# A change to a kernel

A Trainium2 kernel in raw Bass. Each change is traced through the code before it is run; then its result is given, and at the end why.

## The inputs

From the reference program:

~~~python
kernel_name = 'mk_gnn_resnorm_d4_gnn_r8_f0e264'
~~~

The reference program's inputs, by name, type and shape:

~~~text
x: float32 [1024, 512]
src: int32 [17408]
dst: int32 [17408]
edge_attr_32: float32 [17408, 32]
edge_attr_4: float32 [17408, 4]
edge_weight: float32 [17408]
L0_gnn_W_gcn: float32 [2, 512, 512]
L0_gnn_b_gcn: float32 [2, 512]
L0_gnn_W_mlp: float32 [2, 512, 512]
L0_gnn_b_mlp: float32 [2, 512]
L1_gnn_Ws: float32 [8, 512, 64]
L1_gnn_Wb: float32 [8, 64]
L1_gnn_a_w: float32 [8, 128]
L1_gnn_a_b: float32 [8]
L2_gnn_W_pre0: float32 [128, 128]
L2_gnn_b_pre0: float32 [128]
L2_gnn_W_pre1: float32 [128, 128]
L2_gnn_W_nd0: float32 [128, 128]
L2_gnn_b_nd0: float32 [128]
L2_gnn_W_nd1: float32 [128, 128]
L2_gnn_W_g1: float32 [256, 256]
L2_gnn_b_g1: float32 [256]
L2_gnn_W_g2: float32 [256, 256]
L2_gnn_b_g2: float32 [256]
L2_gnn_W_f1: float32 [32, 32]
L2_gnn_W_f2: float32 [32, 512]
L2_gnn_W_s1: float32 [384, 32]
L2_gnn_W_s2: float32 [32, 512]
L2_gnn_W_o0: float32 [128, 128]
L2_gnn_b_o0: float32 [128]
L2_gnn_W_o1: float32 [128, 128]
L3_gnn_wc: float32 [512, 512]
L3_gnn_wn: float32 [512, 512]
L3_gnn_bias: float32 [512]
~~~

## The kernel

This version passes the check below. Parts that the changes do not touch are left out, as marked.

~~~python
from contextlib import ExitStack
import concourse.bass as bass
from concourse import mybir
F32 = mybir.dt.float32
BF16 = mybir.dt.bfloat16
I32 = mybir.dt.int32
I16 = mybir.dt.int16
ALU = mybir.AluOpType
ACT = mybir.ActivationFunctionType
AX = mybir.AxisListType.X
P = 128
N = 1024
NB = N // P
D = 512
FB = D // P
E = 17408
TE = E // P
SUP = 256
TPS = SUP // P
# ... lines 20 to 25 stand in the diff
MUL = 128
BIG = 1e30
EPS = 1e-5
class Core:
    pass
def sbuf(c, name, shape, dtype=F32, stack=None):
    return (stack or c.stack).enter_context(c.nc.sbuf_tensor(name, shape, dtype))
def psum(c, name, shape, stack, dtype=F32):
    return stack.enter_context(c.nc.psum_tensor(name, shape, dtype))
def semaphore(c, name):
    got = c.semaphores.enter_context(c.nc.semaphore(name))
    c.used.append(got)
    return got
def clear_semaphores(c):
# ... lines 40 to 46 stand in the diff
def chained(engine, finished):
    count, before, mark, size = [0], [0], [0], [0]
    def chain(instruction):
        instruction.then_inc(finished, 1)
        count[0] += 1
        engine.wait_ge(finished, before[0] + count[0])
    def turn(i, per):
        before[0], mark[0], size[0] = i * per, count[0], per
    def close(turns):
        assert count[0] - mark[0] == size[0], (count[0] - mark[0], size[0])
        before[0], count[0] = 0, mark[0] + turns * size[0]
    return chain, turn, close
def constants(c):
    nc = c.nc
    c.iota_node = sbuf(c, "iota_node", [P, N], I16)
    c.iota_row = sbuf(c, "iota_row", [P, P], BF16)
    c.iota_tile = sbuf(c, "iota_tile", [P, T], BF16)
    c.iota_sup = sbuf(c, "iota_sup", [P, S], F32)
    c.iota_col = sbuf(c, "iota_col", [P, 1])
    c.ident = sbuf(c, "ident", [P, P])
    c.before = sbuf(c, "before", [P, P])
    c.ones = sbuf(c, "ones", [P, P])
    made = semaphore(c, "constants_made")
    with nc.Block() as block:
        @block.gpsimd
        def _(pool):
            chain, _, _ = chained(pool, made)
# ... lines 74 to 78 left out
            chain(nc.gpsimd.iota(c.iota_sup[:], [[1, S]], base=0, channel_multiplier=0,
# ... lines 80 to 89 left out
def order_edges(c):
# ... lines 91 to 93 left out
    c.block_of_sup = sbuf(c, "block_of_sup", [P, S], F32)
    c.block_reg = sbuf(c, "block_reg", [P, S], I32)
    loaded, loaded_attr, step, placed, attrs_in = (semaphore(c, n) for n in (
        "edges_loaded", "attributes_loaded", "order_step", "edges_placed", "attributes_copied"))
    rows_out, sums_ready, hot_ready, hot_used, perm_ready = (semaphore(c, n) for n in (
        "records_out", "prefix_ready", "places_hot", "places_hot_used", "rows_ready"))
    totals_ready, zero_made, row_numbers = semaphore(c, "totals_ready"), semaphore(c, "zero_made"), semaphore(c, "row_numbers")
    with ExitStack() as stack:
# ... lines 102 to 105 left out
        weight = sb("weight", [P, TE])
# ... lines 107 to 127 left out
        hot_low = sb("hot_low", [P, 2, GT, P], BF16)
        hot_row = sb("hot_row", [P, 2, GT, 2, T], BF16)
        zero = sb("zero", [P, 2 * T], BF16)
        row_f = sb("row_f", [P, T])
        sup_ge = sb("sup_ge", [P, S])
        counts_ps = psum(c, "counts_ps", [P, 2 * NB], stack)
        perm_ps = psum(c, "perm_ps", [P, 2 * T], stack)
        with nc.Block() as block:
            @block.sync
            def _(sp):
                sp.dma_start(ends[:, 0, :], c.ins["src"].rearrange("(p t) -> p t", p=P)).then_inc(loaded, 16)
                sp.dma_start(ends[:, 1, :], c.ins["dst"].rearrange("(p t) -> p t", p=P)).then_inc(loaded, 16)
                sp.dma_start(weight[:], c.ins["edge_weight"].rearrange("(p t) -> p t", p=P)).then_inc(loaded_attr, 16)
# ... lines 141 to 148 left out
            def _(act):
# ... lines 150 to 153 left out
                nc.scalar.copy(record[:, :, R_SH:R_SH + 4], attr4[:]).then_inc(attrs_in, 1)
                nc.scalar.copy(record[:, :, R_W], weight[:]).then_inc(attrs_in, 1)
# ... lines 156 to 161 left out
            def _(dve):
                nc.vector.memset(dummy[:], 0.0).then_inc(zero_made, 1)
                nc.vector.memset(zero[:], 0.0).then_inc(zero_made, 1)
                chain, _, _ = chained(dve, step)
# ... lines 166 to 177 left out
                dve.wait_ge(sums_ready, 1)
# ... lines 179 to 202 left out
                with dve.Fori(0, TE // GT) as i:
                    half = i % 2
                    dve.wait_ge(hot_used, i + 1)
                    for g in range(GT):
                        t = i * GT + g
                        nc.vector.tensor_scalar(hot_low[:, bass.ds(half, 1), g, :], c.iota_row[:],
                                                low[:, bass.ds(t, 1)], None, ALU.is_equal)
                        nc.vector.tensor_scalar(hot_row[:, bass.ds(half, 1), g, 0, :], c.iota_tile[:],
                                                high[:, bass.ds(t, 1)], row_high[:, bass.ds(t, 1)],
                                                ALU.is_equal, ALU.mult)
                        last = nc.vector.tensor_scalar(hot_row[:, bass.ds(half, 1), g, 1, :], c.iota_tile[:],
                                                       high[:, bass.ds(t, 1)], row_low[:, bass.ds(t, 1)],
# ... lines 215 to 227 left out
            def _(pe):
                pe.wait_ge(totals_ready, 1)
                nc.tensor.matmul(counts_ps[:, 0:NB], c.before[:], totals[:], start=True, stop=True)
                nc.tensor.matmul(counts_ps[:, NB:2 * NB], c.ones[:], totals[:], start=True, stop=True) \
                    .then_inc(sums_ready, 1)
                pe.wait_ge(zero_made, 2)
                nc.tensor.matmul(perm_ps[:], zero[:, 0:P], zero[:], start=True, stop=False).then_inc(hot_used, 2)
                with pe.Fori(0, TE // GT) as i:
                    pe.wait_ge(hot_ready, i + 1)
                    half = i % 2
                    for g in range(GT):
                        last = nc.tensor.matmul(perm_ps[:], hot_low[:, bass.ds(half, 1), g, :],
                                                hot_row[:, bass.ds(half, 1), g, :, :], start=False, stop=False)
                    last.then_inc(hot_used, 1)
                nc.tensor.matmul(perm_ps[:], zero[:, 0:P], zero[:], start=False, stop=True).then_inc(perm_ready, 1)
def build_adjacency(c):
    nc = c.nc
    turns = T // GT
    sups = GT // TPS
    c.recs = sbuf(c, "recs", [P, T, REC])
    c.i_local = sbuf(c, "i_local", [P, T])
    c.num_t = sbuf(c, "num_t", [P, NB, N])
    cleared, row_copied, copied, step, onehots, parts, built, added = (semaphore(c, n) for n in (
# ... lines 251 to 257 stand in the diff
        sb = lambda name, shape, dtype=F32: sbuf(c, name, shape, dtype, stack)
        slots = sb("record_slots", [P, GT, REC])
        row_slots = sb("row_slots", [P, GT], I32)
        w_part = sb("w_part", [P, 3, 2, GT])
        w_rest = sb("w_rest", [P, GT])
        hot_j = sb("hot_j", [P, GT, N], BF16)
        hot_i = sb("hot_i", [P, GT, 4, P], BF16)
        built_ps = [psum(c, f"built_ps{b}", [P, NB, 2, P], stack) for b in range(2)]
        with nc.Block() as block:
            @block.gpsimd
            def _(pool):
                nc.gpsimd.memset(c.adj_t[:], 0.0).then_inc(cleared, 1)
                nc.gpsimd.memset(c.num_t[:], 0.0).then_inc(cleared, 1)
                with pool.Fori(0, turns) as i:
                    for g in range(GT):
                        pool.wait_ge(slot_free, i * GT + (g + 1))
                        nc.gpsimd.tensor_copy(row_slots[:, g:g + 1], c.row_of_place[:, bass.ds(i * GT + g, 1)]) \
                            .then_inc(row_copied, 1)
                        pool.wait_ge(row_copied, i * GT + (g + 1))
                        pool.sem_inc(row_seen, 1)
                        nc.gpsimd.indirect_dma_start(
                            slots[:, g, :], None, c.rows[:, :],
                            bass.IndirectOffsetOnAxis(ap=row_slots[:, g:g + 1], axis=0)).then_inc(arrived[g], 16)
            @block.scalar
            def _(act):
                def copy_records(i):
                    for g in range(GT):
                        act.wait_ge(arrived[g], i * 16 + 16)
                        nc.scalar.copy(c.recs[:, bass.ds(i * GT + g, 1), :], slots[:, g:g + 1, :]) \
                            .then_inc(copied, 1)
                        act.wait_ge(copied, i * GT + (g + 1))
                        act.sem_inc(slot_free, 1)
                def weigh(i):
                    for s in range(sups):
                        act.wait_ge(onehots, i * sups + (s + 1))
                        for t in range(TPS * s, TPS * s + TPS):
                            for part, at in enumerate((0, 2, 3)):
                                last = nc.scalar.activation(hot_i[:, t, at, :], hot_i[:, t, 1, :], ACT.Copy,
                                                            scale=w_part[:, part, 0, t:t + 1])
                        last.then_inc(parts, 1)
                act.sem_inc(slot_free, GT)
                copy_records(0)
                with act.Fori(0, turns - 1) as i:
                    copy_records(i + 1)
                    weigh(i)
                weigh(turns - 1)
            @block.vector
            def _(dve):
                chain, turn, close = chained(dve, step)
                def split_weights(i):
                    dve.wait_ge(copied, i * GT + GT)
                    rec = c.recs[:, bass.ds(i * GT, GT), :]
# ... lines 310 to 316 left out
                    chain(nc.vector.scalar_tensor_tensor(
                        c.i_local[:, bass.ds(i * GT, GT)].rearrange("p (s k) -> p s k", k=TPS),
                        c.block_of_sup[:, bass.ds(i * sups, sups)].unsqueeze(2).to_broadcast([P, sups, TPS]),
                        -float(P), rec[:, :, R_I].rearrange("p (s k) -> p s k", k=TPS), ALU.mult, ALU.add))
                def one_hot(i, s):
                    t0 = TPS * s
                    nc.vector.tensor_tensor(
                        hot_i[:, t0:t0 + TPS, 1, :], c.iota_row[:].unsqueeze(1).to_broadcast([P, TPS, P]),
                        c.i_local[:, bass.ds(i * GT + t0, TPS)].unsqueeze(2).to_broadcast([P, TPS, P]), ALU.is_equal)
                    for t in range(t0, t0 + TPS):
                        last = nc.vector.tensor_scalar(hot_j[:, t, :], c.iota_node[:],
                                                       c.recs[:, bass.ds(i * GT + t, 1), R_J], None, ALU.is_equal)
                    last.then_inc(onehots, 1)
                def add_block(i, s):
                    k = dve.value_load(c.block_reg[0:1, bass.ds(i * sups + s, 1)], min_val=0, max_val=NB - 1)
                    dve.wait_ge(built, i * sups + (s + 1))
                    for n, m in enumerate((c.adj_t, c.num_t)):
                        to = m[:, :, bass.ds(k * P, P)]
                        ins = nc.vector.tensor_tensor(to, to, built_ps[s % 2][:, :, n, :], ALU.add)
                        chain(ins)
                    dve.sem_inc(added, 1)
                dve.wait_ge(cleared, 2)
                dve.sem_inc(added, 2)
                split_weights(0)
                for s in range(sups):
                    one_hot(0, s)
                with dve.Fori(0, turns - 1) as i:
                    turn(i, 5 + 2 * sups)
# ... lines 345 to 347 left out
                    one_hot(i + 1, 0)
                    for s in range(1, sups):
                        add_block(i, s)
                        one_hot(i + 1, s)
# ... lines 352 to 355 left out
            def _(pe):
                with pe.Fori(0, turns) as i:
                    for s in range(sups):
                        pe.wait_ge(onehots, i * sups + (s + 1))
                        pe.wait_ge(parts, i * sups + (s + 1))
                        pe.wait_ge(added, i * sups + (s + 1))
# ... lines 362 to 371 left out
def layer_norm(c, name, stack):
# ... lines 373 to 376 left out
    measured, variance_ready, root_ready = (
        semaphore(c, f"{what}_{name}") for what in ("blocks_measured", "variance_ready", "roots_ready"))
# ... lines 379 to 383 left out
    def scale(dve, chain, y, out):
# ... lines 385 to 396 left out
    return measure, root, scale, measured
def gcn(c):
    nc = c.nc
    layers = 2
    loaded, deg_ready, safe_ready, root_ready, scaled, agg_ready, agg_out, lin_ready, lin_out, mlp_ready, h_ready, \
        step, lin_free = (semaphore(c, n) for n in (
# ... lines 403 to 405 left out
    with ExitStack() as stack:
# ... lines 407 to 419 left out
        measure, root, scale, measured = layer_norm(c, "gcn", stack)
# ... lines 421 to 423 left out
        with nc.Block() as block:
# ... lines 425 to 437 left out
            def _(pe):
# ... lines 439 to 447 left out
                for l in range(layers):
                    n = l * 2 * FB
                    for f in range(FB):
                        for half in range(2):
# ... lines 452 to 454 left out
                            for b in range(NB):
                                pe.wait_ge(scaled, l * NB + b + 1)
# ... lines 457 to 499 left out
            def _(dve):
                chain, _, _ = chained(dve, step)
# ... lines 502 to 510 left out
                for b in range(NB):
                    nc.vector.tensor_scalar(hs[:, b, :], c.x[:, b, :], root_p[:, b:b + 1], None, ALU.mult) \
                        .then_inc(scaled, 1)
                for l in range(layers):
# ... lines 515 to 520 left out
                    for b in range(NB):
# ... lines 522 to 527 left out
                        if l + 1 < layers:
                            nc.vector.tensor_scalar(hs[:, b, :], h[:, b % 4, :], root_p[:, b:b + 1], None, ALU.mult) \
                                .then_inc(scaled, 1)
# ... lines 531 to 533 left out
                scale(dve, chain, lambda b: c.x[:, b, :], lambda b: c.x[:, b, :])
def gat(c):
# ... lines 536 to 542 left out
    (loaded, copied, turned, turned_out, wx_ready, wx_out, prod_ready, reduced, set_up, lnready, cnt_ready, cnt_out,
     mask_t_made, diag_s, s_bcast, maxed, scores_done, step, diag_ready, bc_ready, bc_out, low_ready, scored,
     masked_dve, masked_pool, probs_ready, probs_used, heads_out, zero_made, pool_step, neg_ready, log_in,
     log_ready) = (semaphore(c, "gat_" + n) for n in (
         "loaded", "copied", "turned", "turned_out", "wx_ready", "wx_out", "products_ready", "reduced", "set_up",
         "logs_added", "counts_turned", "counts_out", "mask_t_made", "diag_s", "s_broadcast", "maxed",
         "scores_done", "step", "diag_ready", "broadcast", "broadcast_out", "low_slope", "scored", "masked_dve",
         "masked_pool", "probs_ready", "probs_used", "heads_out", "zero_made", "pool_step", "nonedges",
         "log_in", "log_ready"))
    with ExitStack() as outer:
# ... lines 553 to 562 left out
        measure, root, scale, measured = layer_norm(c, "gat", outer)
        with ExitStack() as stack, nc.Block() as block:
# ... lines 565 to 663 left out
            def _(dve):
                chain, _, _ = chained(dve, step)
# ... lines 666 to 689 left out
                for h in range(HEADS):
                    dve.wait_ge(s_bcast, 2 * h + 2)
                    for b in range(NB):
                        dve.wait_ge(maxed, h * NB + b) if h + b else None
                        nc.vector.tensor_tensor_reduce(out=junk, in0=s_ps[h % 2][:], in1=mask_t[:, b, :], scale=1.0,
# ... lines 695 to 704 left out
        with ExitStack() as stack, nc.Block() as block:
# ... lines 706 to 717 left out
            def _(pool):
                def diagonals(i, h):
                    for u in range(4):
                        pool.wait_ge(bc_ready, i * 8 + (4 * h + u + 1))
                        nc.gpsimd.tensor_tensor(
                            diag[:, u, :, :], c.ident[:].unsqueeze(1).to_broadcast([P, 4, P]),
                            arg[:, u // 2, bass.ds(i * 2 + h, 1), 4 * (u % 2):4 * (u % 2) + 4]
# ... lines 725 to 736 left out
                with pool.Fori(0, turns - 1) as i:
# ... lines 738 to 740 left out
            def _(pe):
                pe.sem_inc(bc_ready, 4)
# ... lines 743 to 747 left out
                def pair(i, ends=False):
                    for h in range(2):
# ... lines 750 to 753 left out
                        for b in range(NB):
                            pe.wait_ge(probs_ready, i * PAIR + (NB * h + b + SLOTS + 1))
                            for j in range(NB):
                                at = (j % 4) * (DH + 1)
                                last = nc.tensor.matmul(pv_ps[h][:, j // 4, at:at + DH + 1],
                                                        prob[:, b % SLOTS, j * P:j * P + P],
                                                        wx[:, b, bass.ds(i * 2 + h, 1), :],
# ... lines 761 to 766 left out
                with pe.Fori(0, turns - 1) as i:
# ... lines 768 to 770 left out
            def _(act):
# ... lines 772 to 776 left out
                def low_slope(i, n):
# ... lines 778 to 780 left out
                    nc.scalar.activation(low[:, b % SLOTS, :], args[:, h % 2, 1, :], ACT.Identity,
                                         bias=s_low[:, bass.ds(i * 2 + h, 1), b]).then_inc(low_ready, 1)
# ... lines 783 to 799 left out
                act.sem_inc(bc_out, 2)
                act.sem_inc(probs_ready, SLOTS)
                act.sem_inc(probs_used, SLOTS)
# ... lines 803 to 806 left out
                with act.Fori(0, turns - 1) as i:
# ... lines 808 to 811 left out
            def _(dve):
                chain, turn, close = chained(dve, pool_step)
                dve.sem_inc(scored, SCORED0)
                dve.sem_inc(heads_out, 2)
                def make_score(i, n):
# ... lines 817 to 819 left out
                    nc.vector.scalar_tensor_tensor(score[:, b % SLOTS, :], args[:, h, 0, :],
                                                   s_i[:, bass.ds(i * 2 + h, 1), b], low[:, b % SLOTS, :],
# ... lines 822 to 827 left out
                def divide(i, h):
# ... lines 829 to 836 left out
                    to = c.x[:, :, bass.ds(i * (2 * DH) + h * DH, DH)]
# ... lines 838 to 841 left out
                        if n % NB and (n - 1) % NB in ON_DVE:
                            mask(i, n - 1)
                        if n == NB + 2:
                            dve.wait_ge(probs_used, i * PAIR + (NB + SLOTS))
                            divide(i, 0)
                        if n % NB == NB - 1 and NB - 1 in ON_DVE:
                            mask(i, n)
                    dve.wait_ge(probs_used, i * PAIR + (PAIR + SLOTS))
                    divide(i, 1)
                with dve.Fori(0, turns) as i:
                    turn(i, 6)
                    pair(i)
                close(turns)
                for b in range(NB):
                    measure(b, c.x[:, b, :])
                scale(dve, chain, lambda b: c.x[:, b, :], lambda b: c.x[:, b, :])
HID = 32
# ... lines 859 to 876 stand in the diff
            if u - lag < S:
                stage(u - lag, (u - lag) % UNROLL, (u - lag) // UNROLL)
def interaction(c):
    nc = c.nc
    with ExitStack() as stack:
        c.far = nc.dram_tensor("far_rows", [N, FAR], F32, kind="Internal").ap()
        c.local_rows = nc.dram_tensor("local_rows", [T * P], F32, kind="Internal").ap()
        c.table = sbuf(c, "table", [P, NB, ROW], F32, stack)
        c.w_o = sbuf(c, "w_o", [P, 2, MUL], F32, stack)
        c.b_o = sbuf(c, "b_o", [P, MUL], F32, stack)
        c.w_s1 = sbuf(c, "w_s1", [P, 3, HID], F32, stack)
        c.w_f1 = sbuf(c, "w_f1", [HID, HID], F32, stack)
        c.w_2 = sbuf(c, "w_2", [2 * HID, 4 * MUL], F32, stack)
        interaction_nodes(c)
        c.sums = sbuf(c, "sums", [P, NB, D], F32, stack)
        interaction_edges(c)
        interaction_out(c)
def interaction_nodes(c):
    nc = c.nc
    (loaded, turned, turned_out, step, square_ready, norm_ready, g1_ready, g1_out, act_ready, hid_ready, g2_ready,
     g_ready, xg_ready, p0_ready, p0_out, near_ready, near_out, self_ready, table_ready, stored, exp_ready) = (
        semaphore(c, "node_" + n) for n in (
            "loaded", "turned", "turned_out", "step", "square_ready", "norm_ready", "g1_ready", "g1_out",
            "neg_bias", "hidden_ready", "g2_ready", "g_ready", "gated", "p0_ready", "p0_out", "near_ready",
            "near_out", "self_ready", "table_ready", "stored", "exp_ready"))
    places_turned, places_out = semaphore(c, "places_turned"), semaphore(c, "places_out")
    with ExitStack() as stack, nc.Block() as block:
        sb = lambda name, shape, dtype=F32: sbuf(c, name, shape, dtype, stack)
        tile_rows = sb("tile_rows", [P, 2, P])
        w_pre = sb("w_pre", [P, 2, MUL])
        w_nd = sb("w_nd", [P, 2, MUL])
        w_g = sb("w_g", [P, 2, 2, 2 * MUL])
# ... lines 909 to 911 left out
        b_nd = sb("b_nd", [P, MUL])
        x_t = sb("x_t4", [P, 4, N])
        length = sb("length", [P, N])
        hidden = sb("hidden", [P, 2, N])
# ... lines 916 to 921 left out
        def _(sp):
# ... lines 923 to 944 left out
            sp.dma_start(c.far.rearrange("(b p) r -> p b r", p=P), c.table[:, :, P1_AT:ROW]).then_inc(stored, 16)
# ... lines 946 to 948 left out
        def _(pe):
# ... lines 950 to 953 left out
            for b in range(NB):
# ... lines 955 to 957 left out
                nc.tensor.transpose(to[:, 0, :], c.x[:, b, 0:MUL], c.ident[:])
                vectors = c.x[:, b, MUL:D].rearrange("p (u m) -> p m u", m=3)
# ... lines 960 to 977 left out
            for b in range(NB):
# ... lines 979 to 983 left out
                for m in range(3):
                    last = nc.tensor.matmul(to[:, P1_AT + m * MUL:P1_AT + (m + 1) * MUL], x_t[:, 1 + m, cut],
# ... lines 986 to 988 left out
            for o in range(2):
                for half in range(2):
                    for k in range(2):
                        last = nc.tensor.matmul(ps[2 * o + half][:], w_g[:, 1, k, o * P:o * P + P],
                                                hidden[:, k, half * D:half * D + D], start=(k == 0), stop=(k == 1))
# ... lines 994 to 996 left out
            for b in range(NB):
# ... lines 998 to 1000 left out
                nc.tensor.matmul(to[:, 0:MUL], gate[:, 0, cut], w_nd[:, 0, :], start=True, stop=True)
                for m in range(3):
                    last = nc.tensor.matmul(to[:, (1 + m) * MUL:(2 + m) * MUL], x_t[:, 1 + m, cut], w_nd[:, 1, :],
# ... lines 1004 to 1006 left out
        def _(act):
# ... lines 1008 to 1021 left out
            nc.scalar.activation(length[:], length[:], ACT.Sqrt, scale=1.0 / 3.0).then_inc(norm_ready, 1)
            act.wait_ge(act_ready, 1)
            for o in range(2):
                for half in range(2):
# ... lines 1026 to 1029 left out
                    nc.scalar.activation(expo[:, half, :], ps[u][:], ACT.Exp, bias=b_g_neg[:, o:o + 1],
                                         scale=-1.0).then_inc(exp_ready, 1)
# ... lines 1032 to 1041 left out
        def _(dve):
            chain, _, _ = chained(dve, step)
            dve.wait_ge(loaded, all_loaded)
            nc.vector.tensor_scalar(b_g_neg[:], b_g[:, 0, :], -1.0, None, ALU.mult).then_inc(act_ready, 1)
            chain(nc.vector.tensor_scalar(c.w_2[0:HID, 3 * MUL:], c.w_2[0:HID, 3 * MUL:], 3.0 ** -0.5, None,
# ... lines 1047 to 1049 left out
            square = hidden[:, 0, :]
# ... lines 1051 to 1056 left out
            for o in range(2):
                for half in range(2):
                    u = 2 * o + half
                    dve.wait_ge(exp_ready, u + 1)
                    e = expo[:, half, :]
                    chain(nc.vector.tensor_scalar(e, e, 1.0, None, ALU.add))
                    chain(nc.vector.reciprocal(e, e))
                    nc.vector.scalar_tensor_tensor(hidden[:, o, half * D:half * D + D], ps[u][:],
                                                   b_g[:, 0, o:o + 1], e, ALU.add, ALU.mult).then_inc(hid_ready, 1)
            dve.wait_ge(near_ready, NB)
            dve.wait_ge(g_ready, 4)
            for m in range(3):
                nc.vector.tensor_tensor(x_t[:, 1 + m, :], x_t[:, 1 + m, :], gate[:, 1, :], ALU.mult) \
                    .then_inc(xg_ready, 1)
            for b in range(NB):
                dve.wait_ge(self_ready, b + 1)
                chain(nc.vector.tensor_tensor(c.table[:, b, X_AT:X_AT + MUL], ps[b % 4][:, 0:MUL], b_nd[:], ALU.add))
                nc.vector.tensor_copy(c.table[:, b, X_AT + MUL:ROW], ps[b % 4][:, MUL:D]).then_inc(table_ready, 1)
# ... lines 1075 to 1093 stand in the diff
        index = sb("far_index", [P, UNROLL * TPS], I32)
        half = sb("half", [P, 1])
        far = sb("far", [P, UNROLL, TPS, FAR])
        places = sb("places", [P, 3, SUP])
        hot_t = sb("hot_t", [P, 3, SUP])
        hot = sb("hot", [P, 2, TPS, P])
        attr = sb("attr", [P, 2, TPS, 32])
        attr_t = sb("attr_t", [HID, 2, SUP])
        q = sb("q", [P, 2, HID])
        inner = sb("inner", [P, 2, TPS, MUL])
        inner_t = sb("inner_t", [P, 2, SUP])
        soft = sb("soft", [2 * HID, 2, SUP])
        weight = sb("weight_e", [P, 2, TPS, 4, MUL])
        msg = sb("msg", [P, 2, TPS, 4, MUL])
        firsts = sb("firsts", [P, TPS, 2, MUL])
        dot = sb("dot", [P, TPS, MUL])
        near_ps = psum(c, "near_ps", [P, TPS, D], stack)
# ... lines 1111 to 1116 left out
        def _(sp):
            def load_places(u, r, turn):
                sp.wait_ge(hot_t_ready, free("onehots_turned", u, 3))
                sp.dma_start(places[:, r % 3, :], c.local_rows[bass.ds(u * SUP, SUP)].partition_broadcast(P)) \
                    .then_inc(places_arrived[r % 3], 16)
            staged(sp, [(0, load_places)])
        @block.gpsimd
        def _(pool):
            pool.sem_inc(ip_ready, 2 * FIRST["inner"])
            pool.sem_inc(thirds_ready, FIRST["thirds"])
            def gather(u, r, turn):
                pool.wait_ge(msgs_ready, free("messages", u, UNROLL))
                pool.wait_ge(thirds_ready, free("thirds", u, UNROLL))
                for k in range(TPS):
                    g = TPS * r + k
                    nc.gpsimd.tensor_copy(index[:, g:g + 1], far_node[:, bass.ds(u * TPS + k, 1)]) \
                        .then_inc(index_copied, 1)
                    pool.wait_ge(index_copied, u * TPS + (k + 1))
                    pool.sem_inc(index_seen, 1)
                    nc.gpsimd.indirect_dma_start(far[:, r, k, :], None, c.far[:, :],
                                                 bass.IndirectOffsetOnAxis(ap=index[:, g:g + 1], axis=0)) \
                        .then_inc(arrived[g], 16)
            def take_fixed(u, r, turn):
                pool.wait_ge(turned, free("turned", u, 2))
                nc.gpsimd.tensor_copy(attr[:, r % 2, :, :], c.recs[:, bass.ds(u * TPS, TPS), 0:32]) \
                    .then_inc(attr_ready, 1)
                block_of = pool.value_load(c.block_reg[0:1, bass.ds(u, 1)], min_val=0, max_val=NB - 1)
                pool.wait_ge(hid_ready, free("hidden", u, 2))
                nc.gpsimd.tensor_copy(q[:, r % 2:r % 2 + 1, :], c.table[:, bass.ds(block_of, 1), Q_AT:Q_AT + HID]) \
                    .then_inc(q_ready, 1)
            def add_inner(u, r, turn):
                b = r % 2
                pool.wait_ge(prod_ready, made("products", u))
                pool.wait_ge(turned, free("turned", u, 2))
                nc.gpsimd.tensor_tensor(inner[:, b, :, :], far[:, r, :, 0:MUL], far[:, r, :, MUL:2 * MUL], ALU.add) \
                    .then_inc(ip_ready, 1)
                pool.wait_ge(ip_ready, u * 2 + (1 + 2 * FIRST["inner"]))
                nc.gpsimd.tensor_tensor(inner[:, b, :, :], inner[:, b, :, :], far[:, r, :, 2 * MUL:3 * MUL],
                                        ALU.add) \
                    .then_inc(ip_ready, 1)
            def thirds(u, r, turn):
                b = r % 2
                pool.wait_ge(weights_ready, made("weights", u))
                pool.wait_ge(sums_ready, free("sums", u, 2))
                nc.gpsimd.tensor_tensor(
                    msg[:, b, :, 1:4, :], far[:, r, :, 4 * MUL:].rearrange("p k (m v) -> p k m v", m=3),
                    weight[:, b, :, 2:3, :].to_broadcast([P, TPS, 3, MUL]), ALU.mult).then_inc(thirds_ready, 1)
            pool.wait_ge(index_made, 1)
            staged(pool, [(0, gather), (1, take_fixed), (1, add_inner), (3, thirds)])
        @block.tensor
        def _(pe):
            for semaphore, name in ((near_ready, "near"), (turned, "turned"), (hid_ready, "hidden"),
                                    (filtered, "filtered"), (sums_ready, "sums")):
                pe.sem_inc(semaphore, FIRST[name])
            def gather_near(u, r, turn):
                block_of = pe.value_load(c.block_reg[0:1, bass.ds(u, 1)], min_val=0, max_val=NB - 1)
                pe.wait_ge(hot_t_ready, made("onehots_turned", u))
                pe.wait_ge(prod_ready, free("products", u, 1))
                for k in range(TPS):
                    last = nc.tensor.matmul(near_ps[:, k, 0:3 * MUL], hot_t[:, r % 3, k * P:k * P + P],
                                            c.table[:, bass.ds(block_of, 1), P1_AT:X_AT], start=True, stop=True)
                last.then_inc(near_ready, 1)
            def turn_inner(u, r, turn):
                pe.wait_ge(attr_ready, u + 1)
                pe.wait_ge(ip_ready, made("inner", u, 2))
                pe.wait_ge(turned_out, free("turned_out", u, 1, 2))
                for k in range(TPS):
                    nc.tensor.transpose(turn_ps[:, 0, k * P:k * P + P], inner[:, r % 2, k, :], c.ident[:])
# ... lines 1185 to 1187 left out
            def hidden(u, r, turn):
                b = r % 2
                pe.wait_ge(turned_out, made("turned_out", u, 2))
                pe.wait_ge(q_ready, u + 1)
# ... lines 1192 to 1196 left out
            def filters(u, r, turn):
                b = r % 2
                pe.wait_ge(soft_shifted, made("shifted", u))
                pe.wait_ge(weights_ready, free("weights", u, 1))
                for k in range(TPS):
                    cut = slice(k * P, k * P + P)
                    pe.wait_ge(filter_out, u * (2 * TPS) + (2 * k + 2 * TPS * FIRST["filter_out"]))
                    nc.tensor.matmul(f_ps[:], soft[0:HID, b, cut], c.w_2[0:HID, :], start=True, stop=True) \
                        .then_inc(filt_f, 1)
                    last = nc.tensor.matmul(s_ps[:, k, :], soft[HID:2 * HID, b, cut], c.w_2[HID:2 * HID, :],
                                            start=True, stop=True)
                last.then_inc(filtered, 1)
            def add_up(u, r, turn):
                pe.wait_ge(hot_ready, u + 1)
                pe.wait_ge(msgs_ready, made("messages", u))
                pe.wait_ge(sums_added, free("added", u, 1))
                for k in range(TPS):
# ... lines 1214 to 1220 stand in the diff
                act.sem_inc(semaphore, FIRST[name] * (2 if name == "turned_out" else 2 * TPS))
            act.wait_ge(sums_cleared, 2)
            nc.scalar.preload_act_table_set("natural_log_exp_and_others")
            def take_turned(u, r, turn):
                b = r % 2
                act.wait_ge(turned, made("turned", u))
                act.wait_ge(hid_ready, free("hidden", u, 2))
                nc.scalar.mul(inner_t[:, b, :], turn_ps[:, 0, :], 1.0 / 3.0).then_inc(turned_out, 1)
                nc.scalar.copy(attr_t[:, b, :], turn_ps[0:HID, 1, :]).then_inc(turned_out, 1)
            def take_hidden(u, r, turn):
                b = r % 2
                act.wait_ge(hid_ready, made("hidden", u))
                act.wait_ge(filtered, free("filtered", u, 2))
                to = soft[:, b, :]
                nc.scalar.activation(to, hid_ps[0:2 * HID, 0:SUP], ACT.Abs).then_inc(soft_step, 1)
                act.wait_ge(soft_step, u * 2 + 1)
                nc.scalar.activation(to, to, ACT.Exp, scale=-1.0).then_inc(soft_step, 1)
                act.wait_ge(soft_step, u * 2 + 2)
                nc.scalar.activation(to, to, ACT.Ln, scale=0.5, bias=half[0:2 * HID, 0:1]).then_inc(soft_ready, 1)
            def take_filter(u, r, turn):
                b = r % 2
                act.wait_ge(thirds_ready, free("thirds", u, 2))
                act.wait_ge(msgs_ready, free("messages", u, 2))
                for k in range(TPS):
                    act.wait_ge(filt_f, u * TPS + (k + 1))
                    got = f_ps[:].rearrange("p (a o v) -> p o a v", a=2, o=2)
                    to = weight[:, b, k, :, :].rearrange("p (a o) v -> p o a v", a=2)
# ... lines 1248 to 1254 stand in the diff
            nc.vector.memset(c.sums[:], 0.0).then_inc(sums_cleared, 1)
            nc.vector.memset(half[:], 0.5).then_inc(sums_cleared, 1)
            dve.wait_ge(sums_cleared, 2)
            for semaphore, name in ((hot_t_ready, "onehots_turned"), (prod_ready, "products"),
                                    (soft_shifted, "shifted"), (weights_ready, "weights"),
                                    (msgs_ready, "messages"), (sums_added, "added")):
                dve.sem_inc(semaphore, FIRST[name])
            def one_hot_turned(u, r, turn):
                dve.wait_ge(places_arrived[r % 3], (turn * 2 + r // 3) * 16 + 16)
                dve.wait_ge(near_ready, free("near", u, 3))
                dve.wait_ge(hid_ready, free("hidden", u, 3))
                nc.vector.tensor_scalar(hot_t[:, r % 3, :], places[:, r % 3, :], c.iota_col[:, 0:1], None,
                                        ALU.is_equal).then_inc(hot_t_ready, 1)
            def one_hot(u, r, turn):
                dve.wait_ge(sums_ready, free("sums", u, 2))
                nc.vector.tensor_tensor(
                    hot[:, r % 2, :, :], c.iota_row[:].unsqueeze(1).to_broadcast([P, TPS, P]),
                    c.i_local[:, bass.ds(u * TPS, TPS)].unsqueeze(2).to_broadcast([P, TPS, P]), ALU.is_equal) \
                    .then_inc(hot_ready, 1)
            def product(u, r, turn):
                dve.wait_ge(near_ready, made("near", u))
                for k in range(TPS):
                    dve.wait_ge(arrived[TPS * r + k], turn * 16 + 16)
                nc.vector.tensor_tensor(far[:, r, :, 0:3 * MUL],
                                        near_ps[:, :, 0:3 * MUL], far[:, r, :, 0:3 * MUL], ALU.mult) \
                    .then_inc(prod_ready, 1)
            def shift(u, r, turn):
                dve.wait_ge(soft_ready, u + 1)
                nc.vector.scalar_tensor_tensor(soft[:, r % 2, :], hid_ps[0:2 * HID, 0:SUP], 0.0, soft[:, r % 2, :],
                                               ALU.max, ALU.add).then_inc(soft_shifted, 1)
            def weigh(u, r, turn):
                b = r % 2
                dve.wait_ge(filter_out, made("filter_out", u, 2 * TPS))
                dve.wait_ge(filtered, made("filtered", u))
                nc.vector.tensor_tensor(weight[:, b, :, :, :].rearrange("p k a v -> p k (a v)"),
                                        weight[:, b, :, :, :].rearrange("p k a v -> p k (a v)"), s_ps[:],
# ... lines 1291 to 1320 stand in the diff
                block_of = dve.value_load(c.block_reg[0:1, bass.ds(u, 1)], min_val=0, max_val=NB - 1)
                dve.wait_ge(sums_ready, made("sums", u))
# ... lines 1323 to 1330 stand in the diff
        "own_added", "turned", "turned_out", "ready", "step"))
    with ExitStack() as stack, nc.Block() as block:
        sums_t = sbuf(c, "sums_t", [P, 4, N], F32, stack)
        scalars = sbuf(c, "scalars", [P, 2, MUL], F32, stack)
        measure, root, scale, measured = layer_norm(c, "interaction", stack)
        ps = [psum(c, f"inter_ps{b}", [P, D], stack) for b in range(4)]
        ps_out = [psum(c, f"inter_out_ps{b}", [P, D], stack) for b in range(4)]
        @block.vector
        def _(dve):
            chain, _, _ = chained(dve, step)
            for b in range(NB):
                nc.vector.tensor_tensor(c.sums[:, b, :], c.sums[:, b, :], c.table[:, b, X_AT:ROW], ALU.add) \
                    .then_inc(own_added, 1)
            for b in range(NB):
                dve.wait_ge(out_ready, b + 1)
                got = ps_out[b % 4]
                chain(nc.vector.tensor_tensor(scalars[:, b % 2, :], got[:, 0:MUL], c.b_o[:], ALU.add))
                vectors = c.x[:, b, MUL:D].rearrange("p (u m) -> p m u", m=3)
                nc.vector.scalar_tensor_tensor(vectors, vectors, 2.0, got[:, MUL:D].rearrange("p (m u) -> p m u", m=3),
                                               ALU.mult, ALU.add)
                chain(nc.vector.scalar_tensor_tensor(c.x[:, b, 0:MUL], c.x[:, b, 0:MUL], 2.0, scalars[:, b % 2, :],
                                                     ALU.mult, ALU.add))
                measure(b, c.x[:, b, :])
            scale(dve, chain, lambda b: c.x[:, b, :], lambda b: c.x[:, b, :])
# ... lines 1355 to 1362 left out
        def _(pe):
            for b in range(NB):
# ... lines 1365 to 1367 left out
                for f in range(4):
                    last = nc.tensor.transpose(ps[b % 4][:, f * P:f * P + P], c.sums[:, b, f * P:f * P + P],
# ... lines 1370 to 1379 left out
def graph_conv(c):
    nc = c.nc
    loaded, turned, turned_out, count_ready, beta_ready, beta_out, sum_ready, sum_out, own_ready, step, stored = (
        semaphore(c, "conv_" + n) for n in ("loaded", "turned", "turned_out", "counts_ready", "neighbour_ready",
                                     "neighbour_out", "sums_ready", "sums_out", "own_ready", "step", "stored"))
    with ExitStack() as stack, nc.Block() as block:
# ... lines 1386 to 1392 left out
        measure, root, scale, measured = layer_norm(c, "conv", stack)
# ... lines 1394 to 1397 left out
        def _(sp):
# ... lines 1399 to 1402 left out
            sp.wait_ge(step, 3 + 2 * NB)
# ... lines 1404 to 1452 left out
        def _(dve):
            chain, _, _ = chained(dve, step)
            dve.wait_ge(count_ready, 1)
            chain(nc.vector.reciprocal(inverse[:], count_ps[:]))
            dve.wait_ge(loaded, 48)
            dve.wait_ge(turned, NB)
            for b in range(NB):
                y = c.x[:, b, :]
                chain(nc.vector.tensor_tensor(y, y, bias[:], ALU.add))
                dve.wait_ge(sum_ready, b + 1)
                nc.vector.scalar_tensor_tensor(y, sum_ps[b % 2][:], inverse[:, b:b + 1], y, ALU.mult, ALU.add) \
                    .then_inc(sum_out, 1)
                dve.wait_ge(sum_out, b + 1)
                dve.wait_ge(own_ready, b + 1)
                chain(nc.vector.tensor_tensor(y, y, ps[b % 4][:], ALU.add))
                measure(b, y)
            scale(dve, chain, lambda b: c.x[:, b, :], lambda b: c.x[:, b, :])
def build_program(nc, ins, out, debug=None):
    with ExitStack() as stack:
# ... lines 1472 to 1477 stand in the diff
        c.x = sbuf(c, 'x_sb', [P, NB, D])
        with ExitStack() as c.gcn_stack:
            build_adjacency(c)
            clear_semaphores(c)
            gcn(c)
            clear_semaphores(c)
        gat(c)
        clear_semaphores(c)
        interaction(c)
        clear_semaphores(c)
        graph_conv(c)
        if debug is not None:
            debug(c)
def _debug(c):
    pass
_INS = ['x', 'src', 'dst', 'edge_attr_32', 'edge_attr_4', 'edge_weight', 'L0_gnn_W_gcn', 'L0_gnn_b_gcn',
        'L0_gnn_W_mlp', 'L0_gnn_b_mlp', 'L1_gnn_Ws', 'L1_gnn_Wb', 'L1_gnn_a_w', 'L1_gnn_a_b', 'L2_gnn_W_pre0',
# ... lines 1495 to 1512 left out
~~~

## The check

Each version is built for the chip and then run in the instruction-level simulator with its race detector on. The run must end, and the outputs must be finite and agree with the reference within bounds. A version can fail by a data race, a semaphore race, a deadlock, NaN or inf, wrong values, a read of memory that it has not written, or a refusal by the build. The simulator fills memory that was never written with NaN and refuses most reads of bytes that still belong to an earlier tile. The race detector takes semaphore waits and drains, with what follows from them, as order. Queue order serves between TensorE's matmuls and transposes, except in the row-tile case below; on another engine it does not order a compute instruction's write after an earlier compute instruction's read, whatever the distance. It also counts as data races, when nothing orders them, two engines on one PSUM bank and 32-partition quadrant, reads included; two matmuls from different row tiles of one tiling mode into one bank and quadrant; and two Pool instructions in which different Q7 cores both read or both write the same 16 partitions, the cores being counted from each operand's start partition. A wait on an engine's compute instruction covers its earlier compute instructions. Most reads of SBUF or PSUM bytes last written under another tensor's name are refused, padding included.

## Change 1, to the kernel above

~~~diff
--- before.py
+++ after.py
@@ -20,6 +20,7 @@
 S = E // SUP + NB
 T = S * TPS
 GT = 8
+GATHERS = 12
 REC = 39
 R_SH, R_W, R_I, R_J = 32, 36, 37, 38
 HEADS, DH = 8, 64
@@ -40,7 +41,7 @@
     with c.nc.Block() as block:
         @block.sync
         def _(sp):
-            for one in c.used:
+            for one in c.used + c.gathered:
                 sp.sem_clear(one)
     c.semaphores.close()
     c.used = []
@@ -251,7 +252,7 @@
         "matrices_cleared", "row_number_copied", "record_copied", "adjacency_step", "onehots_ready",
         "weighted_ready", "block_built", "block_added"))
     slot_free, row_seen = semaphore(c, "record_slot_free"), semaphore(c, "row_number_seen")
-    arrived = [semaphore(c, f"record_arrived_{g}") for g in range(GT)]
+    arrived = c.gathered
     stack = c.gcn_stack
     c.adj_t = sbuf(c, "adj_t", [P, NB, N], F32, stack)
     with ExitStack() as stack:
@@ -859,18 +860,19 @@
 Q_AT, P1_AT, X_AT = 0, HID, HID + 3 * MUL
 ROW = X_AT + D
 FAR = ROW - P1_AT
-LAGS = 4
+LAGS = 5
 UNROLL = 6
+HEAD = 10
 def staged(engine, stages):
-    assert (S - LAGS) % UNROLL == 0
-    for u in range(LAGS):
+    assert (S - HEAD) % UNROLL == 0 and HEAD >= LAGS
+    for u in range(HEAD):
         for lag, stage in stages:
             if u >= lag:
-                stage(u - lag, u - lag, 0)
-    with engine.Fori(0, (S - LAGS) // UNROLL) as i:
+                stage(u - lag, (u - lag) % UNROLL, (u - lag) // UNROLL)
+    with engine.Fori(0, (S - HEAD) // UNROLL) as i:
         for k in range(UNROLL):
             for lag, stage in stages:
-                ahead = LAGS + k - lag
+                ahead = HEAD + k - lag
                 stage(i * UNROLL + ahead, ahead % UNROLL, i + ahead // UNROLL)
     for u in range(S, S + LAGS):
         for lag, stage in stages:
@@ -1075,19 +1077,19 @@
 def interaction_edges(c):
     nc = c.nc
     FIRST = dict(onehots_turned=3, near=3, products=1, inner=2, turned=2, turned_out=1, hidden=3, shifted=1,
-                 filtered=2, filter_out=1, weights=2, thirds=UNROLL, messages=UNROLL, sums=2, added=1)
+                 filtered=2, filter_out=1, weights=2, dots=UNROLL, thirds=UNROLL, messages=UNROLL, sums=2, added=1)
     made = lambda name, u, per=1: u * per + (1 + FIRST[name]) * per
     free = lambda name, u, ring, per=1: u * per + (1 + FIRST[name] - ring) * per
     (hot_t_ready, near_ready, prod_ready, ip_ready, turned, turned_out, hid_ready, soft_shifted, filtered, filter_out,
-     weights_ready, thirds_ready, msgs_ready, sums_ready, sums_added) = (semaphore(c, "edge_" + n) for n in FIRST)
+     weights_ready, dots_ready, thirds_ready, msgs_ready, sums_ready, sums_added) = (semaphore(c, "edge_" + n) for n in FIRST)
     (hot_ready, soft_ready, soft_step, filt_f, step, index_copied, index_seen, index_made, sums_cleared, attr_ready,
-     q_ready) = (
+     q_ready, fourth_ready) = (
          semaphore(c, "edge_" + n) for n in (
              "onehot_ready", "softplus_ready", "softplus_step", "attributes_filtered", "step", "index_copied",
-             "index_seen", "indices_made", "sums_cleared", "attributes_ready", "near_scalars_ready"))
-    arrived = [semaphore(c, f"far_row_arrived_{g}") for g in range(UNROLL * TPS)]
+             "index_seen", "indices_made", "sums_cleared", "attributes_ready", "near_scalars_ready", "fourth_ready"))
+    arrived = c.gathered
     places_arrived = [semaphore(c, f"places_arrived_{g}") for g in range(3)]
-    STEPS = 4
+    STEPS = 3
     with ExitStack() as stack, nc.Block() as block:
         sb = lambda name, shape, dtype=F32: sbuf(c, name, shape, dtype, stack)
         far_node = sb("far_node", [P, T], I32)
@@ -1214,7 +1216,7 @@
                     last = nc.tensor.matmul(sum_ps[:], hot[:, r % 2, k, :], msg[:, r % 2, k, :, :], start=(k == 0),
                                             stop=(k == TPS - 1))
                 last.then_inc(sums_ready, 1)
-            staged(pe, [(1, gather_near), (2, turn_inner), (3, filters), (2, hidden), (4, add_up)])
+            staged(pe, [(1, gather_near), (5, add_up), (2, turn_inner), (3, filters), (2, hidden)])
         @block.scalar
         def _(act):
             for semaphore, name in ((turned_out, "turned_out"), (filter_out, "filter_out")):
@@ -1248,7 +1250,16 @@
                     sh0 = c.recs[:, bass.ds(u * TPS + k, 1), R_SH]
                     nc.scalar.activation(to[:, 0, :, :], got[:, 0, :, :], ACT.Copy, scale=sh0).then_inc(filter_out, 1)
                     nc.scalar.copy(to[:, 1, :, :], got[:, 1, :, :]).then_inc(filter_out, 1)
-            staged(act, [(2, take_turned), (3, take_filter), (2, take_hidden)])
+            def scale_vectors(u, r, turn):
+                act.wait_ge(ip_ready, made("inner", u, 2))
+                for k in range(TPS):
+                    for m in range(3):
+                        last = nc.scalar.activation(
+                            far[:, r, k, m * MUL:(m + 1) * MUL], far[:, r, k, (4 + m) * MUL:(5 + m) * MUL], ACT.Copy,
+                            scale=c.recs[:, bass.ds(u * TPS + k, 1), R_SH + 1 + m])
+                last.then_inc(dots_ready, 1)
+            act.sem_inc(dots_ready, FIRST["dots"])
+            staged(act, [(3, scale_vectors), (2, take_turned), (3, take_filter), (2, take_hidden)])
         @block.vector
         def _(dve):
             nc.vector.tensor_copy(far_node[:], c.recs[:, :, R_J]).then_inc(index_made, 1)
@@ -1291,30 +1302,27 @@
                                         ALU.mult).then_inc(weights_ready, 1)
             def messages(u, r, turn):
                 b = r % 2
-                sh = lambda k, m: c.recs[:, bass.ds(u * TPS + k, 1), R_SH + 1 + m]
-                vector = lambda k, m: far[:, r, k, (4 + m) * MUL:(5 + m) * MUL]
-                for m in range(3):
-                    for k in range(TPS):
-                        if m == 0:
-                            last = nc.vector.tensor_scalar(dot[:, k, :], vector(k, m), sh(k, m), None, ALU.mult)
-                        else:
-                            last = nc.vector.scalar_tensor_tensor(dot[:, k, :], vector(k, m), sh(k, m),
-                                                                  dot[:, k, :], ALU.mult, ALU.add)
-                    if m == 2:
-                        dve.wait_ge(weights_ready, made("weights", u))
-                    last.then_inc(step, 1)
-                    dve.wait_ge(step, u * STEPS + (m + 1))
-                nc.vector.tensor_tensor(dot[:], dot[:], weight[:, b, :, 3, :], ALU.mult)
+                scaled = lambda m: far[:, r, :, m * MUL:(m + 1) * MUL]
+                dve.wait_ge(dots_ready, made("dots", u))
+                nc.vector.tensor_tensor(dot[:], scaled(0), scaled(1), ALU.add).then_inc(step, 1)
+                dve.wait_ge(weights_ready, made("weights", u))
                 nc.vector.tensor_tensor(
                     firsts[:], far[:, r, :, 3 * MUL:4 * MUL].unsqueeze(2).to_broadcast([P, TPS, 2, MUL]),
                     weight[:, b, :, 0:2, :], ALU.mult).then_inc(step, 1)
-                dve.wait_ge(step, u * STEPS + STEPS)
+                dve.wait_ge(step, u * STEPS + 1)
+                nc.vector.tensor_tensor(dot[:], dot[:], scaled(2), ALU.add).then_inc(step, 1)
                 dve.wait_ge(thirds_ready, made("thirds", u))
-                nc.vector.tensor_tensor(msg[:, b, :, 0, :], firsts[:, :, 0, :], dot[:], ALU.add)
+                dve.wait_ge(step, u * STEPS + 2)
                 for k in range(TPS):
                     for m in range(3):
-                        last = nc.vector.scalar_tensor_tensor(msg[:, b, k, 1 + m, :], firsts[:, k, 1, :], sh(k, m),
-                                                              msg[:, b, k, 1 + m, :], ALU.mult, ALU.add)
+                        nc.vector.scalar_tensor_tensor(
+                            msg[:, b, k, 1 + m, :], firsts[:, k, 1, :],
+                            c.recs[:, bass.ds(u * TPS + k, 1), R_SH + 1 + m], msg[:, b, k, 1 + m, :], ALU.mult,
+                            ALU.add)
+                dve.wait_ge(step, u * STEPS + 3)
+                nc.vector.tensor_tensor(dot[:], dot[:], weight[:, b, :, 3, :], ALU.mult).then_inc(fourth_ready, 1)
+                dve.wait_ge(fourth_ready, u + 1)
+                last = nc.vector.tensor_tensor(msg[:, b, :, 0, :], firsts[:, :, 0, :], dot[:], ALU.add)
                 last.then_inc(msgs_ready, 1)
                 dve.wait_ge(msgs_ready, made("messages", u))
             def take_sums(u, r, turn):
@@ -1323,8 +1331,8 @@
                 dve.wait_ge(sums_added, free("added", u, 1))
                 to = c.sums[:, bass.ds(block_of, 1), :]
                 nc.vector.tensor_tensor(to, to, sum_ps[:].unsqueeze(1), ALU.add).then_inc(sums_added, 1)
-            staged(dve, [(3, shift), (1, product), (0, one_hot_turned), (4, messages), (3, one_hot), (3, weigh),
-                         (4, take_sums)])
+            staged(dve, [(1, product), (3, shift), (0, one_hot_turned), (4, messages), (4, one_hot),
+                         (5, take_sums), (3, weigh)])
 def interaction_out(c):
     nc = c.nc
     own_added, turned, turned_out, out_ready, step = (semaphore(c, "inter_out_" + n) for n in (
@@ -1472,6 +1480,7 @@
         c = Core()
         c.nc, c.stack, c.semaphores, c.used = nc, stack, ExitStack(), []
         c.ins, c.out = ins, out
+        c.gathered = [stack.enter_context(nc.semaphore(f"gathered_{g}")) for g in range(GATHERS)]
         constants(c)
         order_edges(c)
         clear_semaphores(c)
~~~

### Trace

1. Hunks, in order.
   - `GATHERS = 12`: a new constant.
   - `clear_semaphores` also clears `c.gathered`.
   - `build_adjacency`: `arrived = c.gathered`.
   - `staged`: `LAGS` 4→5 and `HEAD = 10`; this moves the slot and turn arithmetic.
   - `interaction_edges`: adds `dots` (preset 6) and `fourth_ready`; `arrived` is shared; `STEPS` 4→3.
   - PE: `add_up` goes from lag 4 (last) to lag 5 (second).
   - ACT: new `scale_vectors` at lag 3, writing `far[..., 0:384]`.
   - DVE `messages` is rewritten over `dot`, `firsts`, `msg`.
   - DVE stages: `one_hot` lag 4, `take_sums` lag 5, and a new order.
   - `build_program` creates the 12 semaphores.

2. Names. `FIRST` has 16 keys and 16 names unpack, with `dots_ready` between `weights_ready` and `thirds_ready` on both sides. The second tuple has 12 names and 12 strings, `fourth_ready` last on both. Unpacking agrees.

3. Shared semaphores: can a stale count satisfy a wait? Adjacency uses `arrived[0..7]`; T = 152, so 19 turns leave each at 304. ACT waits `i * 16 + 16` for every gather, so no increment is outstanding when the block ends. `clear_semaphores(c)` then runs in its own Block, and again after `gcn` and `gat`. The edge phase therefore begins at 0 and waits `turn * 16 + 16`. `TPS * r + k` reaches at most 11, inside 12. The semaphores enter `stack`, not `c.semaphores`, so they stay allocated when `c.semaphores.close()` runs.

4. `staged` by hand. S = 68 + 8 = 76; (76 − 10) / 6 = 11 exactly.
   - Head: u = 7 at lag 0 gives r = 1, turn = 1. `places_arrived[1]` is awaited at (2 + 0)·16 + 16 = 48, the third use of that slot (1, 4, 7).
   - Loop: i = 0, k = 0, lag 5 gives ahead = 5, item 5, r = 5, turn 0. The head's last lag-5 item was 4. At lag 0: ahead = 10, r = 4, turn 1, item 10.
   - Middle: i = 5, k = 3, lag 4 gives ahead = 9, item 39, r = 3, turn 6; 39 = 6·6 + 3.
   - Last: i = 10, k = 5, lag 0 gives item 75.
   - Tail: u = 76..80; lag 5 ends at 75.
   Each stage sees 0..75 once, with matching slots.

5. New ACT write: `far[:, r, k, m * MUL:(m + 1) * MUL]`. FAR = 928 − 32 = 896, and the source `(4 + m) * MUL` spans 512..896, in bounds. Columns 0:384 hold the product, which Pool's `add_inner` still reads. Does the wait cover both adds? `made("inner", u, 2)` = 2u + 6; Pool presets 4 and adds 2 per item, reaching 2u + 6 only after the second add, itself issued after a wait on the first. So both reads are finished. The product write precedes through `pool.wait_ge(prod_ready, made("products", u))`.
   The source bytes come by DMA. ACT has no wait on `arrived`, but DVE's `product` waits both arrivals before `prod_ready`, Pool waits that, and ACT waits Pool: order follows. An `ACT.Copy` with a per-partition `scale` taken from `c.recs` has the same operands as `sh0` in `take_filter`. SBUF in and out is legal on ScalarE.

6. Is `far` reused too early? `gather(u)` waits `free("messages", u, 6)` = u + 1; with 6 preset this means `messages(u-6)` is complete. That stage waited `made("dots", u)` = u + 7, where ACT gives 6 + (u + 1), and `last` is the sixth ACT instruction. Thus the old ACT reads and writes precede the new DMA. Pool's `thirds` reads 512:896, which ACT only reads; its own wait in `gather` covers reuse.

7. `messages`, u = 0. `dot = s0 + s1` brings `step` to 1, `firsts` to 2, the second add to 3. Can `wait_ge(step, 1)` be met by the `firsts` increment instead? The Trainium skill on PSUM says VectorE's queue is strict FIFO, and both increments ride DVE instructions in order, so value 1 belongs to the first add. For u = 75 the waits are 226, 227 and 228, after 225 earlier counts.
   - The second add reads `dot` after the first is waited.
   - The `msg[1:4]` updates wait `step` 2 (`firsts`) and `thirds_ready` (Pool's partial `msg`).
   - The multiply by `weight[..., 3, :]` waits `step` 3.
   - The last add waits `fourth_ready` u + 1, with no preset and one increment per item.
   The skill page on VectorE warns that DRAIN does not make a same-engine read-after-write safe; each such read here has a semaphore wait in front. The next item's writes of `dot` and `firsts` follow `dve.wait_ge(msgs_ready, made("messages", u))`, which covers the last reads. `firsts` and the multiply read `weight` after `weights_ready` is waited.

8. Values: dot = v0·sh0 + v1·sh1 + v2·sh2 with `R_SH + 1 + m`, then times weight 3, plus `firsts` 0. The removed code formed the same expression. The vector part is unchanged.

9. Rings with new lags.
   - `hot`: `one_hot(u)` waits `free("sums", u, 2)` = u + 1 over a preset of 2, so `add_up(u-2)` is done; `add_up` waits `hot_ready` u + 1.
   - `msg`: Pool's `thirds` waits the same sums; the DVE write of row 0 follows `thirds_ready`, so it inherits that order.
   - `sum_ps`: `add_up(u)` waits `take_sums(u-1)`; `take_sums` waits `made("sums", u)`. Bank sharing is ordered both ways. `c.sums` is guarded by `free("added", u, 1)`.
   - `weight`: ACT's `take_filter(u)` waits `thirds(u-2)` and `messages(u-2)`.

10. Deadlock? Take trip t.
   - PE: `gather_near(t-1)` needs trip t−1 work. `add_up(t-5)` needs `messages(t-5)`, `one_hot(t-5)` and `take_sums(t-6)`, all in DVE trip t−1. `turn_inner(t-2)` needs Pool and ACT trip t−1. `filters(t-3)` needs DVE `shift(t-3)` of trip t, second there, behind `product(t-1)`, which needs `gather_near(t-1)`, first on PE, and Pool's `gather(t-1)` of trip t−1.
   - ACT: `scale_vectors(t-3)` needs Pool trip t−2; `take_turned(t-2)` needs `turn_inner`, ahead of `filters`; `take_filter(t-3)` follows `filters`, releasing k = 1.
   - DVE: `messages(t-4)` needs dots and thirds of trip t−1; `take_sums(t-5)` needs `add_up(t-5)`; `weigh(t-3)` needs `filters` and `take_filter`.
   - Pool: `add_inner(t-1)` needs `product`; `thirds(t-3)` needs `weigh(t-3)` and `add_up(t-5)`.
   Every arrow goes back a trip or forward within one; no cycle. Some of `hidden`'s lines are left out; the printed waits need `take_turned(t-2)` in the same trip, ahead of `take_filter`, and Pool's `take_fixed(t-2)` of trip t−1.

11. Moved order: does anything lean on the old position of `shift` or `add_up`? `shift` waits `soft_ready` and reads `hid_ps`; any guard in `hidden` counts `shifted`, whose order per item is unchanged. `near_ps` reuse waits `product(u-1)`. No printed consumer uses `sums_ready` for anything but `hot`, `msg` and `sum_ps`.

12. Build. No new buffer. The longer head gives more `value_load`s: on PE 9 + 6 + 1 = 16 against 10. How registers are freed is not printed, so nothing follows from it.

13. Weighing. No fault is found. The riskiest new access is ACT overwriting `far[..., 0:384]`; `act.wait_ge(ip_ready, made("inner", u, 2))` closes it against Pool, and `dve.wait_ge(dots_ready, made("dots", u))` with the `msgs_ready` wait in `gather` closes the other side. The forecast is a pass; the remaining doubt lies in the left-out lines of `hidden` and in the builder's resources.

Verdict before the run: it passes the check (chance of passing: 87 in 100).

### Result

The version deadlocked.

~~~text
DeadlockException: Deadlock detected!
simulate(): machine quiescent with 7 timeline(s) still parked — deadlock:
  The program has branches, so an instruction said to be still to come may never run.
  Core 0: PL is stuck at I-5809 (DMACopy, kernel.py:1138): it waits for descriptor-ring space: Sem105 is 144 and must be >= 448.
  Core 0: SP is stuck at I-9846 (FusedRegOps, just before kernel.py:1122): edge_onehots_turned (Sem211) is 60 and must be >= 61. DVE I-8042 (TensorScalarPtr, kernel.py:1277) adds 1 on each pass of its loop, and DVE is stuck in that loop at I-8644; 5 more instructions would add to it.
  Core 0: DVE is stuck at I-8644 (TensorTensor, kernel.py:1289): gathered_5 (Sem105) is 144 and must be >= 160. PL I-5809 (DMACopy, kernel.py:1138) adds 16 on each pass of its loop, and PL is stuck in that loop at I-5809.
  Core 0: ACT is stuck at I-7560 (EventSemaphore, just before kernel.py:1230): edge_turned (Sem215) is 57 and must be >= 58. PE I-6395 (Matmult, kernel.py:1188) adds 1 on each pass of its loop, and PE is stuck in that loop at I-9950; 7 more instructions would add to it.
  Core 0: PE is stuck at I-9950 (FusedRegOps, just before kernel.py:1186): edge_attributes_ready (Sem236) is 55 and must be >= 56. PL I-5529 (TensorCopy, kernel.py:1143) adds 1 on each pass of its loop, and PL is stuck in that loop at I-5809; 6 more instructions would add to it.
~~~

## Trying a fix

PL's DMA at line 1138 waits for ring space: Sem105, which the DVE line names `gathered_5`, is 144 and must reach 448. Adjacency gives that semaphore 19 gathers, 304 counts; 448 is 304 + 144. So ring accounting evidently keeps its running count for a living semaphore, while `for one in c.used + c.gathered:` returned the actual count to zero. At u = 56 nine earlier edge gathers give only 144, and DVE's 160 needs the gather behind PL's wait; SP, ACT and PE follow. A repair must keep real and recorded counts equal. Fresh semaphores per phase would likely serve, but abandon the sharing. Leaving `c.gathered` uncleared keeps it, provided the edge wait starts from 304 for the eight reused semaphores and zero for the other four. The other printed wait, in `copy_records`, starts from zero already.

~~~diff
--- before.py
+++ after.py
@@ -42,5 +42,5 @@
         @block.sync
         def _(sp):
-            for one in c.used + c.gathered:
+            for one in c.used:
                 sp.sem_clear(one)
     c.semaphores.close()
@@ -1286,5 +1286,6 @@
                 dve.wait_ge(near_ready, made("near", u))
                 for k in range(TPS):
-                    dve.wait_ge(arrived[TPS * r + k], turn * 16 + 16)
+                    earlier = T // GT * 16 if TPS * r + k < GT else 0
+                    dve.wait_ge(arrived[TPS * r + k], turn * 16 + (16 + earlier))
                 nc.vector.tensor_tensor(far[:, r, :, 0:3 * MUL],
                                         near_ps[:, :, 0:3 * MUL], far[:, r, :, 0:3 * MUL], ALU.mult) \
~~~

Without the clear, `gathered_5` stands at 448 after the gather of item 50, which meets PL's wait, and DVE waits 464 for item 56. The first edge wait on a reused semaphore is 320, so the adjacency count of 304 cannot satisfy it; the last is 512. Semaphores 8 to 11 still start from zero. The risks are a limit on wait values, the uncleared counts at the end, and a fault in the new pipeline that this deadlock hid. Chance of passing: 86 in 100.

The patched version passed the check.

The run confirms that the patched lines close the deadlock and that no further fault shows in the check; the patched version was not run on a chip. The patch cures the fault: the counts now run on through both phases, and the edge waits start from them. It gives up the clear of the shared semaphores and adds no order. The two hunks were run together, so neither is proven alone.

## Why change 1 failed

A ring-space wait goes by the increments counted for a semaphore, and `sem_clear` alone does not take back the ones already counted. That rule is read from the message's arithmetic and borne out by the passing run. Before the change each phase made its own `arrived` semaphores, so no living one was reused after a clear. If the ring wait is an instruction in the built program, a chip would hang as well; that stays unclear.

The trace in hindsight. Step 3 went wrong. It asked only whether a stale count could satisfy a written wait, and concluded "The edge phase therefore begins at 0 and waits `turn * 16 + 16`". That holds for the real counts and the written waits. But the step took the written waits for the only users of the semaphore, and never asked whether the count behind Pool's `indirect_dma_start` is cleared too. The printed code showed one living semaphore passed to `.then_inc(arrived[g], 16)` in two phases with a `sem_clear` between. The Trainium skill's page on DMA says that SWDGE descriptors sit in rings in an SBUF carveout, so ring space had to be reclaimed by something.

Step 10's "no cycle" covers only the printed waits, so it missed Pool's ring wait. Step 13's "No fault is found" rests on both.

To carry over. When a change makes a semaphore that Pool's gathers increment outlive a `sem_clear`, check the DMA's ring-space wait as well as the written waits: here it still expected the count from before the clear.
